# Attention phase: per-quarter transpose and store of the head output, and up-projection weights loaded in ten column slices

A Trainium2 kernel in raw Bass for eight cores, reviewed for correctness before it was run.

## The reference

~~~python
import numpy as np
import jax
import jax.numpy as jnp
def _softmax(x, axis=-1):
    return jax.nn.softmax(x, axis=axis)
def _gelu(x):
    return jax.nn.gelu(x, approximate=True)
def _silu(x):
    return jax.nn.silu(x)
def _sigmoid(x):
    return jax.nn.sigmoid(x)
def _layernorm(x, axis=-1, eps=1e-5):
    m = jnp.mean(x, axis=axis, keepdims=True)
    v = jnp.var(x, axis=axis, keepdims=True)
    return (x - m) / jnp.sqrt(v + eps)
def _scatter_add(tgt, idx, src, axis=0):
    return tgt.at[idx].add(src)
def _segment_sum(src, seg, n):
    return jax.ops.segment_sum(src, seg, n)
kernel_name = 'mk_recurrent_d1_jaxref_2048_70be0d'
def setup_inputs(seed: int = 0):
    np.random.seed(seed)
    _w = jnp.asarray
    def _L0_attn_setup():
        import jax, jax.numpy as jnp
        import numpy as np
        import math
        DIM = 2048
        NH = 16
        Q_RANK = 1536
        KV_RANK = 512
        D_NOPE = 128
        D_ROPE = 64
        D_V = 128
        EPS = 1e-06
        B, S = (2, 2048)
        THETA = 10000.0
        def _rms_norm(x, w):
            return x * jax.lax.rsqrt(jnp.mean(x * x, axis=-1, keepdims=True) + EPS) * w
        def _rope_cos_sin(seq_len, d):
            inv_freq = 1.0 / THETA ** (jnp.arange(0, d, 2, dtype=jnp.float32) / d)
            t = jnp.arange(seq_len, dtype=jnp.float32)
            freqs = jnp.outer(t, inv_freq)
            return (jnp.cos(freqs), jnp.sin(freqs))
        def _apply_rope(x, cos, sin):
            x1 = x[..., 0::2]
            x2 = x[..., 1::2]
            c = cos[None, :, None, :]
            s = sin[None, :, None, :]
            o1 = x1 * c - x2 * s
            o2 = x1 * s + x2 * c
            return jnp.stack([o1, o2], axis=-1).reshape(x.shape)
        if __name__ == '__main__':
            inp = setup_inputs()
            y = jax.jit(reference)(**inp)
            print(y.shape, y.dtype)
        key = jax.random.key(seed)
        ks = jax.random.split(key, 10)
        sd = 0.02
        return {'x': jax.random.normal(ks[0], (B, S, DIM), dtype=jnp.float32), 'wq_down': jax.random.normal(ks[1], (Q_RANK, DIM), dtype=jnp.float32) * sd, 'wq_up': jax.random.normal(ks[2], (NH * D_NOPE, Q_RANK), dtype=jnp.float32) * sd, 'wq_rope': jax.random.normal(ks[3], (NH * D_ROPE, Q_RANK), dtype=jnp.float32) * sd, 'q_norm_w': jnp.ones((Q_RANK,), dtype=jnp.float32), 'wkv_down': jax.random.normal(ks[4], (KV_RANK, DIM), dtype=jnp.float32) * sd, 'kv_norm_w': jnp.ones((KV_RANK,), dtype=jnp.float32), 'wkv_up': jax.random.normal(ks[5], (NH * (D_NOPE + D_V), KV_RANK), dtype=jnp.float32) * sd, 'wk_rope': jax.random.normal(ks[6], (D_ROPE, DIM), dtype=jnp.float32) * sd, 'wo': jax.random.normal(ks[7], (DIM, NH * D_V), dtype=jnp.float32) * sd}
    _L0_attn_in = _L0_attn_setup()
    def _L0_ffn_setup():
        import jax, jax.numpy as jnp
        import numpy as np
        HIDDEN = 2048
        INTER = 5632
        B, S = (2, 2048)
        def _ternary(key, shape):
            return jax.random.randint(key, shape, -1, 2).astype(jnp.float32)
        key = jax.random.key(seed)
        ks = jax.random.split(key, 7)
        x = jax.random.normal(ks[0], (B, S, HIDDEN), dtype=jnp.float32)
        gate_w = _ternary(ks[1], (INTER, HIDDEN))
        up_w = _ternary(ks[2], (INTER, HIDDEN))
        down_w = _ternary(ks[3], (HIDDEN, INTER))
        gate_s = jax.random.uniform(ks[4], (INTER,), minval=0.01, maxval=0.1, dtype=jnp.float32)
        up_s = jax.random.uniform(ks[5], (INTER,), minval=0.01, maxval=0.1, dtype=jnp.float32)
        down_s = jax.random.uniform(ks[6], (HIDDEN,), minval=0.01, maxval=0.1, dtype=jnp.float32)
        return {'x': x, 'gate_w': gate_w, 'up_w': up_w, 'down_w': down_w, 'gate_s': gate_s, 'up_s': up_s, 'down_s': down_s}
    _L0_ffn_in = _L0_ffn_setup()
    _d = {
        "L0_attn_x": _L0_attn_in["x"],
        "L0_attn_wq_down": _L0_attn_in["wq_down"],
        "L0_attn_wq_up": _L0_attn_in["wq_up"],
        "L0_attn_wq_rope": _L0_attn_in["wq_rope"],
        "L0_attn_q_norm_w": _L0_attn_in["q_norm_w"],
        "L0_attn_wkv_down": _L0_attn_in["wkv_down"],
        "L0_attn_kv_norm_w": _L0_attn_in["kv_norm_w"],
        "L0_attn_wkv_up": _L0_attn_in["wkv_up"],
        "L0_attn_wk_rope": _L0_attn_in["wk_rope"],
        "L0_attn_wo": _L0_attn_in["wo"],
        "L0_ffn_gate_w": _L0_ffn_in["gate_w"],
        "L0_ffn_up_w": _L0_ffn_in["up_w"],
        "L0_ffn_down_w": _L0_ffn_in["down_w"],
        "L0_ffn_gate_s": _L0_ffn_in["gate_s"],
        "L0_ffn_up_s": _L0_ffn_in["up_s"],
        "L0_ffn_down_s": _L0_ffn_in["down_s"],
    }
    _x0 = _d["L0_attn_x"]
    _d["L0_attn_x"] = jax.random.normal(jax.random.fold_in(jax.random.key(seed), 1), (4, 4096, 2048), dtype=_x0.dtype)
    del _x0
    return _d
def reference(L0_attn_x, L0_attn_wq_down, L0_attn_wq_up, L0_attn_wq_rope, L0_attn_q_norm_w, L0_attn_wkv_down, L0_attn_kv_norm_w, L0_attn_wkv_up, L0_attn_wk_rope, L0_attn_wo, L0_ffn_gate_w, L0_ffn_up_w, L0_ffn_down_w, L0_ffn_gate_s, L0_ffn_up_s, L0_ffn_down_s):
    def _L0_attn_ref(x, wq_down, wq_up, wq_rope, q_norm_w, wkv_down, kv_norm_w, wkv_up, wk_rope, wo):
        import jax, jax.numpy as jnp
        import numpy as np
        import math
        DIM = 2048
        NH = 16
        Q_RANK = 1536
        KV_RANK = 512
        D_NOPE = 128
        D_ROPE = 64
        D_V = 128
        EPS = 1e-06
        B, S = (2, 2048)
        THETA = 10000.0
        def _rms_norm(x, w):
            return x * jax.lax.rsqrt(jnp.mean(x * x, axis=-1, keepdims=True) + EPS) * w
        def _rope_cos_sin(seq_len, d):
            inv_freq = 1.0 / THETA ** (jnp.arange(0, d, 2, dtype=jnp.float32) / d)
            t = jnp.arange(seq_len, dtype=jnp.float32)
            freqs = jnp.outer(t, inv_freq)
            return (jnp.cos(freqs), jnp.sin(freqs))
        def _apply_rope(x, cos, sin):
            x1 = x[..., 0::2]
            x2 = x[..., 1::2]
            c = cos[None, :, None, :]
            s = sin[None, :, None, :]
            o1 = x1 * c - x2 * s
            o2 = x1 * s + x2 * c
            return jnp.stack([o1, o2], axis=-1).reshape(x.shape)
        if __name__ == '__main__':
            inp = setup_inputs()
            y = jax.jit(reference)(**inp)
            print(y.shape, y.dtype)
        bs, seq_len, _ = x.shape
        q_c = _rms_norm(x @ wq_down.T, q_norm_w)
        q_nope = (q_c @ wq_up.T).reshape(bs, seq_len, NH, D_NOPE)
        q_pe = (q_c @ wq_rope.T).reshape(bs, seq_len, NH, D_ROPE)
        kv_c = _rms_norm(x @ wkv_down.T, kv_norm_w)
        kv_up = (kv_c @ wkv_up.T).reshape(bs, seq_len, NH, D_NOPE + D_V)
        k_nope = kv_up[..., :D_NOPE]
        v = kv_up[..., D_NOPE:]
        k_rope_shared = (x @ wk_rope.T).reshape(bs, seq_len, 1, D_ROPE)
        cos, sin = _rope_cos_sin(seq_len, D_ROPE)
        q_pe = _apply_rope(q_pe, cos, sin)
        k_rope_shared = _apply_rope(k_rope_shared, cos, sin)
        k_rope = jnp.broadcast_to(k_rope_shared, (bs, seq_len, NH, D_ROPE))
        q = jnp.concatenate([q_nope, q_pe], axis=-1)
        k = jnp.concatenate([k_nope, k_rope], axis=-1)
        scale = 1.0 / math.sqrt(D_NOPE + D_ROPE)
        scores = jnp.einsum('bqhd,bkhd->bhqk', q, k) * scale
        causal = jnp.tril(jnp.ones((seq_len, seq_len), dtype=bool))
        scores = jnp.where(causal[None, None], scores, -jnp.inf)
        probs = jax.nn.softmax(scores.astype(jnp.float32), axis=-1).astype(q.dtype)
        out = jnp.einsum('bhqk,bkhd->bqhd', probs, v)
        out = out.reshape(bs, seq_len, NH * D_V)
        return out @ wo.T
    def _L0_ffn_ref(x, gate_w, up_w, down_w, gate_s, up_s, down_s):
        import jax, jax.numpy as jnp
        import numpy as np
        HIDDEN = 2048
        INTER = 5632
        B, S = (2, 2048)
        def _ternary(key, shape):
            return jax.random.randint(key, shape, -1, 2).astype(jnp.float32)
        b, s, h = x.shape
        xf = x.reshape(b * s, h)
        g = jnp.einsum('th,ih->ti', xf, gate_w) * gate_s
        u = jnp.einsum('th,ih->ti', xf, up_w) * up_s
        hdn = jax.nn.silu(g) * u
        out = jnp.einsum('ti,hi->th', hdn, down_w) * down_s
        return out.reshape(b, s, -1)
    x = L0_attn_x
    xn = _layernorm(x, axis=-1)
    s = _L0_attn_ref(xn, L0_attn_wq_down, L0_attn_wq_up, L0_attn_wq_rope, L0_attn_q_norm_w, L0_attn_wkv_down, L0_attn_kv_norm_w, L0_attn_wkv_up, L0_attn_wk_rope, L0_attn_wo)
    g = _silu(_L0_ffn_ref(xn, L0_ffn_gate_w, L0_ffn_up_w, L0_ffn_down_w, L0_ffn_gate_s, L0_ffn_up_s, L0_ffn_down_s))
    x = x + s * g
    return x
~~~

## The kernel before

This version passed the check below.

Parts that the change does not touch are left out, as marked.

~~~python
import math
import numpy as np
import ml_dtypes
from contextlib import ExitStack
import concourse.bass as bass
import concourse.mybir as mybir
from concourse.bass_utils import run_bass_kernel_spmd
F32 = mybir.dt.float32
BF16 = mybir.dt.bfloat16
AF = mybir.ActivationFunctionType
ALU = mybir.AluOpType
AX = mybir.AxisListType
BF = ml_dtypes.bfloat16
B_, S, D = 4, 4096, 2048
NH, DN, DR, DV = 16, 128, 64, 128
QR, KVR, INTER = 1536, 512, 5632
NDC = D // 128
NRQ = QR // 128
NRKV = KVR // 128
NIC = INTER // 128
SCALE = 1.0 / math.sqrt(DN + DR)
EPS_LN, EPS_RMS = 1e-5, 1e-6
NEG = -1.0e30
THETA = 10000.0
OWN = S // 2
NB = OWN // 128
VS = 132
def _own_rows(par):
    return np.concatenate([np.arange(128) + (2 * i + par) * 128 for i in range(NB)])
def _angles(positions):
    invf = THETA ** (-np.arange(0, DR, 2, dtype=np.float64) / DR)
    ang = np.asarray(positions, dtype=np.float64)[None, :] * invf[:, None]
    return np.cos(ang).astype(np.float32), np.sin(ang).astype(np.float32)
def _tiles(mat, rows, cols):
    r, c = mat.shape
    return np.ascontiguousarray(
        mat.reshape(r // rows, rows, c // cols, cols).transpose(2, 1, 0, 3)
        .reshape(c // cols * rows, r // rows * cols))
def _prep(inputs):
    a = lambda x: np.ascontiguousarray(np.asarray(x, dtype=np.float32))
# ... lines 41 to 47 left out
    w["wqr"] = _tiles(wqr[perm].T, 128, 256)
    kvu = a(inputs["L0_attn_wkv_up"]).reshape(NH, DN + DV, KVR)
    qu = a(inputs["L0_attn_wq_up"]).reshape(NH, DN, QR)
    ups = []
    for h in range(NH):
        ups.append(np.concatenate([_tiles(kvu[h, :DN].T, 128, 128), _tiles(kvu[h, DN:].T, 128, 128),
                                   _tiles(qu[h].T, 128, 128)], axis=1))
    w["wup"] = np.concatenate(ups, axis=0)
    w["woP"] = _tiles(a(inputs["L0_attn_wo"]).T, 128, 512)
    w["gateP"] = _tiles(a(inputs["L0_ffn_gate_w"]).T, 128, 128)
    w["upP"] = _tiles(a(inputs["L0_ffn_up_w"]).T, 128, 128)
    w["downP"] = _tiles(a(inputs["L0_ffn_down_w"]).T, 128, 512)
    w["qnw"] = a(a(inputs["L0_attn_q_norm_w"]).reshape(NRQ, 128).T)
    w["kvnw"] = a(a(inputs["L0_attn_kv_norm_w"]).reshape(NRKV, 128).T)
    w["gs"] = a(a(inputs["L0_ffn_gate_s"]).reshape(NIC, 128).T)
    w["us"] = a(a(inputs["L0_ffn_up_s"]).reshape(NIC, 128).T)
    w["ds"] = a(np.broadcast_to(a(inputs["L0_ffn_down_s"])[None, :], (128, D)))
    w["ident16"] = np.eye(128, dtype=BF)
    w["ident32"] = np.eye(128, dtype=np.float32)
    x = np.asarray(inputs["L0_attn_x"], dtype=np.float32)
    maps, metas = [], []
    for c in range(8):
        b, par = c // 2, c % 2
        own, oth = _own_rows(par), _own_rows(1 - par)
        rows = np.concatenate([own, oth])
        m = dict(w)
        m["xk"] = np.ascontiguousarray(x[b][rows])
        cos, sin = _angles(rows)
        m["csk"] = np.ascontiguousarray(np.concatenate([cos, cos, -sin, sin], axis=0))
        m["csq"] = np.ascontiguousarray(np.concatenate([np.tile(cos[:, :OWN], (4, 1)),
                                                        np.tile(sin[:, :OWN], (4, 1))], axis=0))
        q, k = np.arange(128)[:, None], np.arange(128)[None, :]
        tri = np.where(k <= q, 0.0, NEG)
        far = np.full((128, 128), 0.0 if par == 1 else NEG)
        m["mask"] = np.concatenate([tri, far], axis=1).astype(BF)
        maps.append(m)
        metas.append(own)
    return maps, metas
class KB:
    SEMS = (["ph", "p", "v", "a", "g", "qc", "wa0", "wa1", "wa2", "xb0", "xb1", "xb2", "xst0", "xst1", "cs0", "cs1",
             "kst", "qst0", "qst1", "qst2", "qst3", "wr0", "wr1", "wr2", "wr3", "csq",
             "kv0", "kv1", "kv2", "kv3", "kv4", "kv5", "kv6", "kv7", "wu0", "wu1", "qp0", "qp1",
             "ot0", "ot1", "ost0", "ost1", "dcast"]
            + [f"t{i}" for i in range(7)] + [f"xt{z}{t}" for z in range(4) for t in range(2)] + [f"wq{z}" for z in range(6)]
            + ["cc", "cx0", "cx1", "cot", "gw0", "gw1", "dw0", "dw1", "dw2", "wo", "x0", "x1", "out0", "out1"])
    SELF = -1
    COMPUTE = ("ph", "p", "v", "a", "g")
    LATE = ("dcast",)
    def __init__(self):
        self.dry = True
        self.n = {s: 0 for s in self.SEMS}
        self.ms = {}
        self.sh = {}
        self.lastwait = {}
    def inc(self, instr, sem, k=1):
        self.n[sem] += k
        if not self.dry:
            instr.then_inc(self.sh[sem], k)
    def mark(self, key, sem):
        if self.dry:
            self.ms[key] = self.n[sem]
    def due(self, eng, sem, val):
        if val is None or val <= 0:
            return None
        k = (id(eng), sem)
        if self.lastwait.get(k, -1) >= val:
            return None
        self.lastwait[k] = val
        return val
    def wait(self, eng, sem, key):
        if self.dry:
            return
        val = self.n[sem] if key == self.SELF else self.ms.get(key)
        val = self.due(eng, sem, val)
        if val is not None:
            eng.wait_ge(self.sh[sem], val)
    def go(self, eng, make, waits, sem, key=None, k=1):
        if self.dry:
            self.n[sem] += k
            if key is not None:
                self.ms[key] = self.n[sem]
            return
        left = []
        for ws, wk in waits:
            val = self.n[ws] if wk == self.SELF else self.ms.get(wk)
            val = self.due(eng, ws, val)
            if val is not None:
                left.append((ws, val))
        for ws, val in left[:-1]:
            eng.wait_ge(self.sh[ws], val)
# ... lines 138 to 144 left out
class DryEng:
    def __getattr__(self, name):
        return lambda *a, **k: _DryInstr()
def r3(ap2d, nchunks):
    return ap2d.rearrange("p (a f) -> p a f", a=nchunks)
LAG = 6
NX = 3
NP, NPT, NS = 5, 7, 3
BORDER = [15, 0, 14, 1, 13, 2, 12, 3, 11, 4, 10, 5, 9, 6, 8, 7]
def build():
    nc = bass.Bass("TRN2", target_bir_lowering=False)
    dt = lambda name, shape, dtype, kind: nc.dram_tensor(name, shape, dtype, kind=kind).ap()
# ... lines 157 to 164 left out
    wqr_d = dt("wqr", [4 * 128, NRQ * 256], F32, ein)
    wup_d = dt("wup", [NH * 128, 20 * 128], F32, ein)
    wo_d = dt("woP", [4 * 128, NH * 512], F32, ein)
    gate_d = dt("gateP", [NIC * 128, D], F32, ein)
    up_d = dt("upP", [NIC * 128, D], F32, ein)
# ... lines 170 to 180 left out
    qpscr = dt("qpscr", [8 * 128, OWN], BF16, "Internal")
    oscr = dt("oscr", [4 * 128, NH * 512], BF16, "Internal")
    d16 = dt("d16", [4 * 128, NIC * 512], BF16, "Internal")
    wo16 = dt("wo16", [4 * 128, NH * 512], BF16, "Internal")
    kb = KB()
    SELF = KB.SELF
    with ExitStack() as gctx:
        sbt = lambda n, sh, d: gctx.enter_context(nc.sbuf_tensor(n, sh, d))
# ... lines 189 to 191 left out
        mask = sbt("mask_s", [128, 256], BF16)
        scq = sbt("scq", [128, NB], F32)
        for s in KB.SEMS:
            kb.sh[s] = gctx.enter_context(nc.semaphore("sem_" + s))
        blk = gctx.enter_context(nc.Block())
        on = {"sync": blk.sync, "gpsimd": blk.gpsimd, "tensor": blk.tensor,
              "vector": blk.vector, "scalar": blk.scalar}
        own_sem = {"sync": None, "gpsimd": "g", "tensor": "p", "vector": "v", "scalar": "a"}
        phase_idx = [0]
        def run_phase(sections):
            def wrap(name, fn):
                def g(e):
                    if not kb.dry and phase_idx[0]:
                        e.wait_ge(kb.sh["ph"], 5 * phase_idx[0])
                    pre = dict(kb.n)
                    fn(e)
                    for s_ in KB.SEMS:
                        if s_ not in KB.COMPUTE and s_ not in KB.LATE and kb.n[s_] != pre[s_]:
                            kb.wait(e, s_, SELF)
                    if own_sem[name]:
# ... lines 212 to 226 left out
        sbr = lambda n, sh, d: rctx.enter_context(nc.sbuf_tensor(n, sh, d))
        qraw = sbr("qraw", [128, NRQ * OWN], BF16)
        kro = sbr("kro", [128, S], BF16)
        with ExitStack() as ctx:
            sb = lambda n, sh, d: ctx.enter_context(nc.sbuf_tensor(n, sh, d))
            ps = lambda n, sh, d: ctx.enter_context(nc.psum_tensor(n, sh, d))
# ... lines 233 to 256 left out
            CSEQ = [8, 9, 0, 10, 1, 11, 2, 12, 3, 13, 4, 14, 5, 15, 6, 7]
            NC = len(CSEQ)
            LNS = 2 * NC
# ... lines 260 to 288 left out
            EV = sched()
# ... lines 290 to 347 left out
            def a_gp(e):
                H = NDC * KVR // 2
# ... lines 350 to 354 left out
                H = NDC * 256
# ... lines 356 to 360 left out
                for ev_ in EV:
                    if ev_[0] == "job":
# ... lines 363 to 374 left out
                        if r == 2:
                            for t in range(2):
                                kb.wait(e, f"xt{n % 4}{t}", f"a_xt_{n}_{t}")
                            c = CSEQ[n]
                            dst = r3(xnscr[(c // 2) * 128:(c // 2 + 1) * 128, :], NDC)
# ... lines 380 to 392 left out
            def a_tensor(e):
# ... lines 394 to 397 left out
                for ev_ in EV:
                    if ev_[0] == "job":
                        _, n, job = ev_
                        if n != seen_chunk:
                            for t in range(2):
                                kb.wait(e, f"xt{n % 4}{t}", f"a_xt_{n}_{t}")
                            seen_chunk = n
                        if job[0] == "q":
                            kb.wait(e, f"wq{job[1]}", f"a_wq_{job[1]}")
                        if job[0] == "kv":
                            kb.wait(e, "v", f"a_ka_{n - 2}")
# ... lines 409 to 413 left out
                        X = xt[n % 4]
                        for z in range(1 if job[0] == "kr" else 2):
                            for dc in range(NDC):
# ... lines 417 to 419 left out
                                elif job[0] == "kr":
                                    wt = wkr[:, dc * 128:(dc + 1) * 128]
                                else:
                                    k0 = job[1] * NDC * 256 + dc * 256 + z * 128
                                    wt = wqd[:, k0:k0 + 128]
# ... lines 425 to 429 left out
                    elif ev_[0] in ("kb", "qc"):
# ... lines 431 to 433 left out
                        if ev_[0] == "kb":
                            kb.wait(e, "g", f"a_kadd_{n}")
                            mm_ = e.matmul(ps_st[:, 0:256], ones[:], acck[1][:, 0:256], start=True, stop=True)
                        else:
                            kb.wait(e, "g", f"a_add_{n}_5")
                            for tt in range(2):
# ... lines 440 to 444 left out
                        kb.mark(f"a_{ev_[0]}_{n}", "p")
            def newton(e, n, tag, cols, out_ap, mul):
                u, w, r0, t2 = (c_[:] for c_ in cols)
                kb.go(e, lambda: e.tensor_tensor(t2, r0, r0, ALU.mult), [("a", f"a_r0_{tag}_{n}"), ("v", SELF)], "v")
                kb.go(e, lambda: e.tensor_tensor(t2, t2, u, ALU.mult), [("v", SELF)], "v")
                kb.go(e, lambda: e.tensor_scalar(t2, t2, -0.5 * mul, 1.5 * mul, ALU.mult, ALU.add), [("v", SELF)], "v")
                kb.go(e, lambda: e.tensor_tensor(out_ap, r0, t2, ALU.mult), [("v", SELF)], "v", f"a_rs_{tag}_{n}")
            def a_vec(e):
                kb.go(e, lambda: e.memset(ones[:], 1.0), [], "v", "a_ones")
                kb.go(e, lambda: e.memset(kro[64:128, :], 0.0), [], "v")
                for ev_ in EV:
                    if ev_[0] == "L1":
# ... lines 457 to 463 left out
                        kb.go(e, lambda: e.bn_aggr(mv[sl][:], st6[sl][:]), [("v", SELF)], "v")
                        kb.go(e, lambda: e.tensor_scalar(ln[sl][:, 0:1], mv[sl][:, 1:2], EPS_LN, None,
                                                         ALU.add, ALU.bypass), [("v", SELF)], "v")
                        kb.go(e, lambda: e.reciprocal(ln[sl][:, 1:2], ln[sl][:, 0:1]),
# ... lines 468 to 480 left out
                    elif ev_[0] == "job":
# ... lines 482 to 484 left out
                        if job[0] == "q":
                            kb.wait(e, "qc", "a_consts")
                            r = job[1]
                            dst = r3(qraw[:], NRQ)[:, 2 * r:2 * r + 2, c * 256:(c + 1) * 256]
                            wt = qnw[:, 2 * r:2 * r + 2].unsqueeze(2).broadcast_to([128, 2, 256])
                            kb.go(e, lambda: e.tensor_tensor(dst, r3(bk[:], 2), wt, ALU.mult),
                                  [("a", f"a_sq_{n}_q_{r}")], "v", f"a_ev_{(n,) + job}")
                        elif job[0] == "kr":
# ... lines 493 to 499 left out
                    elif ev_[0] in ("kb", "qc"):
                        n = ev_[1]
                        u, w, dim, N = ((nu, nr, KVR, 256) if ev_[0] == "kb" else (sqc[0], sqc[1], QR, 2))
                        kb.go(e, lambda: e.tensor_scalar(u[:], ps_st[:, 0:N], 1.0 / dim, EPS_RMS,
                                                         ALU.mult, ALU.add),
# ... lines 505 to 524 left out
            def a_scalar(e):
                for ev_ in EV:
# ... lines 527 to 531 left out
                    elif ev_[0] == "L2":
                        _, n, t = ev_
                        tt = n * 2 + t
                        if tt >= 2:
                            pn, pt = (tt - 2) // 2, tt % 2
                            kb.wait(e, f"xt{pn % 4}{pt}", f"a_xt_{pn}_{pt}")
                        kb.go(e, lambda: e.activation(xn[tt % 2][:], xb[tt % NX][:], AF.Identity,
                                                      bias=ln[tt % NX][:, 5:6], scale=ln[tt % NX][:, 4:5]),
                              [("v", f"a_ln_{n}_{t}")], "a", f"a_xn_{n}_{t}")
                    elif ev_[0] == "job":
                        _, n, job = ev_
                        if job[0] == "kr":
                            continue
                        nm, r = job
                        bk = bank(n, job)
                        if nm == "kv":
                            dst = acck[r]
                            w_ = [("p", f"a_kb_{n - 1}")]
                        elif r == 0:
                            dst = accq
                            w_ = [("p", f"a_qc_{q_prev[n]}")]
                        else:
                            dst = sq[r % 2]
                            w_ = [("g", sq_prev[(n, r)])]
                        kb.go(e, lambda: e.activation(dst[:], bk[:], AF.Square),
                              w_ + [("p", f"a_mm_{n}_{job}")], "a", f"a_sq_{n}_{nm}_{r}")
                    elif ev_[0] in ("kb", "qc"):
                        n = ev_[1]
                        w, r0 = (nr, nr) if ev_[0] == "kb" else (sqc[1], sqc[2])
                        kb.go(e, lambda: e.activation(r0[:], w[:], AF.Sqrt),
                              [("v", f"a_w1_{ev_[0]}_{n}")], "a", f"a_r0_{ev_[0]}_{n}")
            run_phase([("sync", a_sync), ("gpsimd", a_gp), ("tensor", a_tensor),
                       ("vector", a_vec), ("scalar", a_scalar)])
        bctx = gctx.enter_context(ExitStack())
        sbb = lambda n, sh, d: bctx.enter_context(nc.sbuf_tensor(n, sh, d))
        kvcn = sbb("kvcn", [128, NRKV * S], BF16)
        wup = [sbb(f"wup{i}", [128, 20 * 128], BF16) for i in range(2)]
        def load_wup(e, h):
            kb.inc(e.dma_start(out=wup[h % 2][:], in_=wup_d[h * 128:(h + 1) * 128, :]), f"wu{h % 2}", 16)
            kb.mark(f"b_wu_{h}", f"wu{h % 2}")
        with ExitStack() as ctx:
            sb = lambda n, sh, d: ctx.enter_context(nc.sbuf_tensor(n, sh, d))
            ps = lambda n, sh, d: ctx.enter_context(nc.psum_tensor(n, sh, d))
            wqr = [sb(f"wqr{i}", [128, NRQ * 256], BF16) for i in range(4)]
            cq = sb("cq", [128, OWN], F32)
            sn = sb("sn", [128, OWN], F32)
            rp = [[sb(f"rp{i}_{j}", [128, 512], F32) for j in range(4)] for i in range(2)]
            qst = [[sb(f"qst{i}_{z}", [128, 512], BF16) for z in range(2)] for i in range(2)]
            ps_r = [ps(f"ps_r{i}", [128, 512], F32) for i in range(6)]
            def r_sync(e):
                kb.inc(e.dma_start(out=cq[:], in_=csq_d[0:128, :]), "csq", 16)
                kb.inc(e.dma_start(out=sn[:], in_=csq_d[128:256, :]), "csq", 16)
                kb.mark("r_cs", "csq")
                for c in range(8):
                    kb.inc(e.dma_start(out=r3(kvcn[:], NRKV)[:, :, c * 512:(c + 1) * 512],
                                       in_=r3(kvscr[c * 128:(c + 1) * 128, :], NRKV)), f"kv{c}", 16)
                    kb.mark(f"r_kv_{c}", f"kv{c}")
            def r_gp(e):
                for hg in range(4):
                    kb.inc(e.dma_start(out=wqr[hg][:], in_=wqr_d[hg * 128:(hg + 1) * 128, :]), f"wr{hg}", 16)
                    kb.mark(f"r_w_{hg}", f"wr{hg}")
                    if hg < 2:
                        load_wup(e, hg)
                for hg in range(4):
                    for c in range(4):
                        u = hg * 4 + c
                        kb.wait(e, f"qst{(u % 2) * 2}", f"r_st_{u - 2}_0")
                        kb.wait(e, f"qst{(u % 2) * 2 + 1}", f"r_st_{u - 2}_1")
                        R = rp[u % 2]
# ... lines 601 to 618 left out
            def r_vec(e):
                kb.wait(e, "csq", "r_cs")
                for hg in range(4):
                    for c in range(4):
                        u = hg * 4 + c
                        R = rp[u % 2]
                        cc, ss = cq[:, c * 512:(c + 1) * 512], sn[:, c * 512:(c + 1) * 512]
                        E, O = ps_r[(u % 3) * 2], ps_r[(u % 3) * 2 + 1]
# ... lines 627 to 644 left out
        with ExitStack() as ctx:
            sb = lambda n, sh, d: ctx.enter_context(nc.sbuf_tensor(n, sh, d))
            ps = lambda n, sh, d: ctx.enter_context(nc.psum_tensor(n, sh, d))
            kk = [sb(f"kk{i}", [128, S], BF16) for i in range(2)]
            vv = [sb(f"vv{i}", [128, 32 * VS], BF16) for i in range(2)]
            qn = [sb(f"qn{i}", [128, OWN], BF16) for i in range(2)]
            qp = [sb(f"qp{i}", [128, OWN], BF16) for i in range(2)]
            pp = [sb(f"pp{i}", [128, 1024], BF16) for i in range(NP)]
            pt = [sb(f"pt{i}", [128, 1024], BF16) for i in range(NPT)]
            ost = [sb(f"ost{i}", [128, OWN], BF16) for i in range(2)]
            ot = [sb(f"ot{i}", [128, OWN], BF16) for i in range(2)]
            oacc = [sb(f"oacc{i}", [128, VS], F32) for i in range(4)]
            nmx = [sb(f"nmx{i}", [128, 1], F32) for i in range(8)]
            bia = [sb(f"bia{i}", [128, 1], F32) for i in range(8)]
            fac = [sb(f"fac{i}", [128, 1], F32) for i in range(8)]
            linv = [sb(f"linv{i}", [128, 1], F32) for i in range(4)]
            ps_s = [ps(f"ps_s{i}", [128, 1024], F32) for i in range(NS)]
            ps_o = [ps(f"ps_o{i}", [128, 512], F32) for i in range(2)]
            UNITS = []
            for h in range(NH):
                for oi, i in enumerate(BORDER):
                    ns = i // 4 + 1
                    for s_ in range(ns):
                        UNITS.append((h, i, s_, ns, h * NB + oi))
            NU = len(UNITS)
            PER_H = NU // NH
            PIECES = []
            for c in range(2):
                PIECES += [("q", 2 * c), ("k", 2 * c), ("k", 2 * c + 4), ("v", 2 * c), ("v", 2 * c + 4)]
            NPC = len(PIECES)
            AT = {}
            for k in range(NPC):
                AT.setdefault(LAG + 2 + k * (PER_H - LAG - 2) // NPC, []).append(k)
            LASTU = {h: (h + 1) * PER_H - 1 for h in range(NH)}
            def width(i, s_, ns):
                return 512 if s_ < ns - 1 else 128 * (i % 4 + 1)
            def steps():
                ev = [("piece", 0, k) for k in range(NPC)]
                for n in range(NU + LAG + 1):
                    if n >= LAG + 1:
                        ev.append(("merge", n - LAG - 1))
                    if n < NU:
                        ev.append(("S", n))
                    if n >= LAG and n - LAG < NU:
                        ev.append(("PV", n - LAG))
                    if n < NU and UNITS[n][0] + 1 < NH:
                        ev += [("piece", UNITS[n][0] + 1, k) for k in AT.get(n % PER_H, [])]
                return ev
            EV = steps()
            ring, freed = {}, []
            for ev_ in EV:
                if ev_[0] in ("S", "piece"):
                    ring[ev_] = len(freed)
                    freed.append(f"b_exp_{ev_[1]}" if ev_[0] == "S" else f"b_ue_{ev_[1]}_{ev_[2]}")
            def buf(ev_):
                return ps_s[ring[ev_] % NS]
            def emptied(ev_):
                k = ring[ev_] - NS
                return freed[k] if k >= 0 else None
            def b_sync(e):
                ot_next = 0
                for n in range(NU + LAG + 5):
                    if n < NU:
                        h, i, s_, ns, _ = UNITS[n]
                        w2 = 2 * width(i, s_, ns)
                        kb.wait(e, "a", f"b_exp_{n}")
                        kb.wait(e, "p", f"b_pv_{n - NPT}")
                        s_t = f"t{n % NPT}"
                        kb.inc(e.dma_start_transpose(out=r3(pt[n % NPT][:, 0:w2], w2 // 128),
                                                     in_=pp[n % NP][:, 0:w2]), s_t, 16)
                        kb.mark(f"b_t_{n}", s_t)
                    if ot_next < NH and n >= LASTU[ot_next] + LAG + 4:
                        h = ot_next
                        kb.wait(e, "g", f"b_on_{h * NB + NB - 1}")
                        kb.wait(e, f"ost{h % 2}", f"b_ost_{h - 2}")
                        kb.inc(e.dma_start_transpose(out=r3(ot[h % 2][:], NB), in_=ost[h % 2][:]), f"ot{h % 2}", 16)
                        kb.mark(f"b_ot_{h}", f"ot{h % 2}")
                        ot_next += 1
            def b_gp(e):
                for i in range(2):
                    kb.go(e, lambda: e.memset(qp[i][64:128, :], 0.0), [("g", SELF)], "g")
                    kb.go(e, lambda: e.memset(r3(vv[i][:], 32)[:, :, 128:129], 1.0), [("g", SELF)], "g", "b_init")
                def load_qp(h):
                    for z in range(2):
                        row = ((h // 4) * 2 + z) * 128 + 32 * (h % 4)
                        kb.inc(e.dma_start(out=qp[h % 2][z * 32:(z + 1) * 32, :],
                                           in_=qpscr[row:row + 32, :]), f"qp{h % 2}", 16)
                    kb.mark(f"b_qp_{h}", f"qp{h % 2}")
                load_qp(0)
                load_qp(1)
                def store_o(h):
                    kb.wait(e, f"ot{h % 2}", f"b_ot_{h}")
                    dst = oscr.rearrange("(g p) (h f) -> p g h f", p=128, h=NH)
                    kb.inc(e.dma_start(out=dst[:, :, h, :], in_=r3(ot[h % 2][:], 4)), f"ost{h % 2}", 16)
                    kb.mark(f"b_ost_{h}", f"ost{h % 2}")
                for h in range(NH):
                    for oi, i in enumerate(BORDER):
                        row = h * NB + oi
                        if oi == 0:
                            kb.wait(e, f"ot{h % 2}", f"b_ot_{h - 2}")
                        kb.go(e, lambda: e.tensor_scalar(ost[h % 2][:, i * 128:(i + 1) * 128],
                                                         oacc[row % 4][:, 0:128], linv[row % 4][:], None,
                                                         ALU.mult, ALU.bypass),
                              [("g", SELF), ("v", f"b_li_{row}")], "g", f"b_on_{row}")
                        if oi == 1 and h + 2 < NH:
                            kb.wait(e, "p", f"b_pc_{h}_{NPC - 1}")
                            load_wup(e, h + 2)
                        if oi == 2 and 1 <= h and h + 1 < NH:
                            kb.wait(e, "p", f"b_s_{LASTU[h - 1]}")
                            load_qp(h + 1)
                        if oi == 6 and h >= 1:
                            store_o(h - 1)
                store_o(NH - 1)
            def b_tensor(e):
                for c in range(8):
                    kb.wait(e, f"kv{c}", f"r_kv_{c}")
                for ev_ in EV:
                    if ev_[0] == "piece":
                        _, h, k = ev_
                        kind, c0 = PIECES[k]
                        kb.wait(e, f"wu{h % 2}", f"b_wu_{h}")
                        kb.wait(e, "a", emptied(ev_))
                        W = wup[h % 2]
                        for z in range(2):
                            c = c0 + z
                            bk = buf(ev_)[:, z * 512:(z + 1) * 512]
                            if kind == "q":
                                for r in range(NRQ):
                                    mm_ = e.matmul(bk, W[:, (8 + r) * 128:(9 + r) * 128],
                                                   qraw[:, r * OWN + c * 512:r * OWN + (c + 1) * 512],
                                                   start=(r == 0), stop=(r == NRQ - 1))
                            elif kind == "k":
                                for r in range(NRKV):
                                    mm_ = e.matmul(bk, W[:, r * 128:(r + 1) * 128],
                                                   kvcn[:, r * S + c * 512:r * S + (c + 1) * 512],
                                                   start=(r == 0), stop=(r == NRKV - 1))
                            else:
                                for u in range(4):
                                    for r in range(NRKV):
                                        k0 = r * S + (c * 4 + u) * 128
                                        mm_ = e.matmul(bk[:, u * 128:(u + 1) * 128], kvcn[:, k0:k0 + 128],
                                                       W[:, (4 + r) * 128:(5 + r) * 128],
                                                       start=(r == 0), stop=(r == NRKV - 1))
                        kb.inc(mm_, "p")
                        kb.mark(f"b_pc_{h}_{k}", "p")
                    elif ev_[0] == "S":
                        n = ev_[1]
                        h, i, s_, ns, _ = UNITS[n]
                        w = width(i, s_, ns)
                        if n % PER_H == 0:
                            kb.wait(e, "a", f"b_ue_{h}_{NPC - 1}")
# ... lines 796 to 798 left out
                        P = r3(buf(ev_)[:], 2)
                        diag = s_ == ns - 1
                        qs = slice(i * 128, (i + 1) * 128)
                        ks = [slice(z * OWN + s_ * 512, z * OWN + s_ * 512 + w) for z in range(2)]
                        for z in range(2):
                            e.matmul(P[:, z, 0:w], qn[h % 2][:, qs], kk[h % 2][:, ks[z]],
# ... lines 805 to 814 left out
                    elif ev_[0] == "PV":
                        n = ev_[1]
                        h, i, s_, ns, _ = UNITS[n]
                        w = width(i, s_, ns)
                        kb.wait(e, f"t{n % NPT}", f"b_t_{n}")
                        kb.wait(e, "v", f"b_mg_{n - 2}")
                        nt = w // 128
                        V = r3(vv[h % 2][:], 32)
                        for j in range(2 * nt):
                            kt = (j // nt) * NB + s_ * 4 + j % nt
                            mm_ = e.matmul(ps_o[n % 2][:, 0:129], pt[n % NPT][:, j * 128:(j + 1) * 128],
                                           V[:, kt, 0:129], start=(j == 0), stop=(j == 2 * nt - 1))
                        kb.inc(mm_, "p")
                        kb.mark(f"b_pv_{n}", "p")
            def b_vec(e):
                for ev_ in EV:
                    if ev_[0] == "S":
                        n = ev_[1]
                        h, i, s_, ns, _ = UNITS[n]
                        w = width(i, s_, ns)
                        kb.wait(e, "a", f"b_exp_{n - 7}")
                        kb.go(e, lambda: e.tensor_reduce(nmx[n % 8][:], r3(buf(ev_)[:], 2)[:, :, 0:w],
                                                         AX.XY, ALU.max, negate=True),
                              [("p", f"b_s_{n}")], "v")
                        if s_ == 0:
                            kb.go(e, lambda: e.tensor_scalar(bia[n % 8][:], nmx[n % 8][:], scq[:, i:i + 1],
                                                             None, ALU.mult, ALU.bypass),
                                  [("v", SELF)], "v", f"b_bia_{n}")
                        else:
                            kb.go(e, lambda: e.tensor_scalar(bia[n % 8][:], nmx[n % 8][:], scq[:, i:i + 1],
                                                             bia[(n - 1) % 8][:], ALU.mult, ALU.min),
                                  [("v", SELF)], "v", f"b_bia_{n}")
                    elif ev_[0] == "merge":
                        n = ev_[1]
                        h, i, s_, ns, row = UNITS[n]
                        A = oacc[row % 4]
                        O = ps_o[n % 2]
                        if s_ == 0:
                            kb.wait(e, "g", f"b_on_{row - 4}")
                            kb.go(e, lambda: e.tensor_copy(A[:, 0:129], O[:, 0:129]),
                                  [("p", f"b_pv_{n}")], "v", f"b_mg_{n}")
                        else:
                            kb.go(e, lambda: e.scalar_tensor_tensor(A[:, 0:129], A[:, 0:129], fac[n % 8][:],
                                                                    O[:, 0:129], ALU.mult, ALU.add),
                                  [("p", f"b_pv_{n}"), ("a", f"b_fac_{n}"), ("v", SELF)], "v", f"b_mg_{n}")
                        if s_ == ns - 1:
                            kb.go(e, lambda: e.reciprocal(linv[row % 4][:], A[:, 128:129]),
                                  [("v", SELF)], "v", f"b_li_{row}")
            def b_scalar(e):
                for ev_ in EV:
                    if ev_[0] == "S":
                        n = ev_[1]
                        h, i, s_, ns, _ = UNITS[n]
                        w = width(i, s_, ns)
                        if n >= NP:
                            kb.wait(e, f"t{(n - NP) % NPT}", f"b_t_{n - NP}")
                        kb.go(e, lambda: e.activation(r3(pp[n % NP][:, 0:2 * w], 2),
                                                      r3(buf(ev_)[:], 2)[:, :, 0:w], AF.Exp,
                                                      bias=bia[n % 8][:], scale=scq[:, i:i + 1]),
                              [("v", f"b_bia_{n}")], "a", f"b_exp_{n}")
# ... lines 875 to 879 left out
                    elif ev_[0] == "piece":
                        _, h, k = ev_
                        kind, c = PIECES[k]
                        if k == 0 and h >= 2:
                            kb.wait(e, "p", f"b_pv_{LASTU[h - 2]}")
                        if kind == "q":
                            dst, src = qn[h % 2][:, c * 512:(c + 2) * 512], buf(ev_)[:]
                        elif kind == "k":
                            dst, src = kk[h % 2][:, c * 512:(c + 2) * 512], buf(ev_)[:]
                        else:
                            dst, src = r3(vv[h % 2][:], 32)[:, c * 4:(c + 2) * 4, 0:128], r3(buf(ev_)[:], 8)
                        kb.go(e, lambda: e.activation(dst, src, AF.Copy), [("p", f"b_pc_{h}_{k}")], "a",
                              f"b_ue_{h}_{k}")
            run_phase([("sync", b_sync), ("gpsimd", b_gp), ("tensor", b_tensor),
# ... lines 894 to 896 left out
        with ExitStack() as ctx:
            sb = lambda n, sh, d: ctx.enter_context(nc.sbuf_tensor(n, sh, d))
            ps = lambda n, sh, d: ctx.enter_context(nc.psum_tensor(n, sh, d))
            hdn = sb("hdn", [128, NIC * 1024], BF16)
            xc = [sb(f"xc{i}", [128, NDC * 512], BF16) for i in range(2)]
            oc = sb("oc", [128, NH * 512], BF16)
            gw = [sb(f"gw{i}", [128, D], BF16) for i in range(2)]
            uw = [sb(f"uw{i}", [128, D], BF16) for i in range(2)]
# ... lines 905 to 913 left out
            NGU = NIC * 2
            def c_sync(e):
# ... lines 916 to 921 left out
                q = 0
                kb.wait(e, "dcast", "c_cast")
                for g in range(4):
                    kb.wait(e, "p", f"c_wo_{g - 1}_3")
# ... lines 926 to 933 left out
                    for db in range(4):
                        for pc in range(11):
# ... lines 936 to 941 left out
                            if pc == 2:
                                kb.wait(e, "p", f"c_wo_{g}_{db - 1}" if db else f"c_wo_{g - 1}_3")
                                kb.inc(e.dma_start(out=wo[:], in_=wo16[db * 128:(db + 1) * 128, :]), "wo", 16)
                                kb.mark(f"c_wol_{g}_{db}", "wo")
# ... lines 946 to 1106 left out
_BUILD_CACHE = {}
# ... lines 1108 to 1118 left out
~~~

## The change

The head output used to be transposed as one 2048-column DMA and stored as one DMA after the whole head had finished. It is now cut into four 512-column quarters. Two of them leave in the middle of the head, because the block order `BORDER` completes quarters 3 and 0 after eight rows. The prefetch of `wup` for head h+2 is spread over ten 256-column DMAs, one per row, so that no single large transfer delays the probability transposes. Each quarter of `ot` and `ost` gets its own semaphore for each buffer parity.

~~~diff
--- before.py
+++ after.py
@@ -86,10 +86,10 @@
 class KB:
     SEMS = (["ph", "p", "v", "a", "g", "qc", "wa0", "wa1", "wa2", "xb0", "xb1", "xb2", "xst0", "xst1", "cs0", "cs1",
              "kst", "qst0", "qst1", "qst2", "qst3", "wr0", "wr1", "wr2", "wr3", "csq",
              "kv0", "kv1", "kv2", "kv3", "kv4", "kv5", "kv6", "kv7", "wu0", "wu1", "qp0", "qp1",
-             "ot0", "ot1", "ost0", "ost1", "dcast"]
-            + [f"t{i}" for i in range(7)] + [f"xt{z}{t}" for z in range(4) for t in range(2)] + [f"wq{z}" for z in range(6)]
+             "dcast"]
+            + [f"t{i}" for i in range(7)] + [f"{k}{z}{q}" for k in ("ot", "ost") for z in range(2) for q in range(4)] + [f"xt{z}{t}" for z in range(4) for t in range(2)] + [f"wq{z}" for z in range(6)]
             + ["cc", "cx0", "cx1", "cot", "gw0", "gw1", "dw0", "dw1", "dw2", "wo", "x0", "x1", "out0", "out1"])
     SELF = -1
     COMPUTE = ("ph", "p", "v", "a", "g")
     LATE = ("dcast",)
@@ -565,10 +565,11 @@
         bctx = gctx.enter_context(ExitStack())
         sbb = lambda n, sh, d: bctx.enter_context(nc.sbuf_tensor(n, sh, d))
         kvcn = sbb("kvcn", [128, NRKV * S], BF16)
         wup = [sbb(f"wup{i}", [128, 20 * 128], BF16) for i in range(2)]
-        def load_wup(e, h):
-            kb.inc(e.dma_start(out=wup[h % 2][:], in_=wup_d[h * 128:(h + 1) * 128, :]), f"wu{h % 2}", 16)
+        def load_wup(e, h, part=None):
+            cols = slice(0, 2560) if part is None else slice(part * 256, (part + 1) * 256)
+            kb.inc(e.dma_start(out=wup[h % 2][:, cols], in_=wup_d[h * 128:(h + 1) * 128, cols]), f"wu{h % 2}", 16)
             kb.mark(f"b_wu_{h}", f"wu{h % 2}")
         with ExitStack() as ctx:
             sb = lambda n, sh, d: ctx.enter_context(nc.sbuf_tensor(n, sh, d))
             ps = lambda n, sh, d: ctx.enter_context(nc.psum_tensor(n, sh, d))
@@ -675,8 +676,12 @@
             AT = {}
             for k in range(NPC):
                 AT.setdefault(LAG + 2 + k * (PER_H - LAG - 2) // NPC, []).append(k)
             LASTU = {h: (h + 1) * PER_H - 1 for h in range(NH)}
+            LASTROW = {}
+            for n, (h, i, s_, ns, row) in enumerate(UNITS):
+                LASTROW[h, row - h * NB] = n
+            QUARTERS = {3: (7, 4), 0: (7, 7), 2: (15, 4), 1: (15, 7)}
             def width(i, s_, ns):
                 return 512 if s_ < ns - 1 else 128 * (i % 4 + 1)
             def steps():
                 ev = [("piece", 0, k) for k in range(NPC)]
@@ -701,10 +706,13 @@
             def emptied(ev_):
                 k = ring[ev_] - NS
                 return freed[k] if k >= 0 else None
             def b_sync(e):
-                ot_next = 0
-                for n in range(NU + LAG + 5):
+                turn = {}
+                for h in range(NH):
+                    for q, (oi, late) in QUARTERS.items():
+                        turn.setdefault(LASTROW[h, oi] + LAG + late, []).append((h, q))
+                for n in range(NU + LAG + 8):
                     if n < NU:
                         h, i, s_, ns, _ = UNITS[n]
                         w2 = 2 * width(i, s_, ns)
                         kb.wait(e, "a", f"b_exp_{n}")
@@ -712,15 +720,14 @@
                         s_t = f"t{n % NPT}"
                         kb.inc(e.dma_start_transpose(out=r3(pt[n % NPT][:, 0:w2], w2 // 128),
                                                      in_=pp[n % NP][:, 0:w2]), s_t, 16)
                         kb.mark(f"b_t_{n}", s_t)
-                    if ot_next < NH and n >= LASTU[ot_next] + LAG + 4:
-                        h = ot_next
-                        kb.wait(e, "g", f"b_on_{h * NB + NB - 1}")
-                        kb.wait(e, f"ost{h % 2}", f"b_ost_{h - 2}")
-                        kb.inc(e.dma_start_transpose(out=r3(ot[h % 2][:], NB), in_=ost[h % 2][:]), f"ot{h % 2}", 16)
-                        kb.mark(f"b_ot_{h}", f"ot{h % 2}")
-                        ot_next += 1
+                    for h, q in turn.get(n, []):
+                        kb.wait(e, "g", f"b_on_{h * NB + QUARTERS[q][0]}")
+                        kb.wait(e, f"ost{h % 2}{q}", f"b_ost_{h - 2}_{q}")
+                        cols = slice(q * 512, (q + 1) * 512)
+                        kb.inc(e.dma_start_transpose(out=r3(ot[h % 2][:, cols], 4), in_=ost[h % 2][:, cols]), f"ot{h % 2}{q}", 16)
+                        kb.mark(f"b_ot_{h}_{q}", f"ot{h % 2}{q}")
             def b_gp(e):
                 for i in range(2):
                     kb.go(e, lambda: e.memset(qp[i][64:128, :], 0.0), [("g", SELF)], "g")
                     kb.go(e, lambda: e.memset(r3(vv[i][:], 32)[:, :, 128:129], 1.0), [("g", SELF)], "g", "b_init")
@@ -731,31 +738,35 @@
                                            in_=qpscr[row:row + 32, :]), f"qp{h % 2}", 16)
                     kb.mark(f"b_qp_{h}", f"qp{h % 2}")
                 load_qp(0)
                 load_qp(1)
-                def store_o(h):
-                    kb.wait(e, f"ot{h % 2}", f"b_ot_{h}")
-                    dst = oscr.rearrange("(g p) (h f) -> p g h f", p=128, h=NH)
-                    kb.inc(e.dma_start(out=dst[:, :, h, :], in_=r3(ot[h % 2][:], 4)), f"ost{h % 2}", 16)
-                    kb.mark(f"b_ost_{h}", f"ost{h % 2}")
+                def store_o(h, quarters):
+                    for q in quarters:
+                        kb.wait(e, f"ot{h % 2}{q}", f"b_ot_{h}_{q}")
+                        kb.inc(e.dma_start(out=oscr[q * 128:(q + 1) * 128, h * 512:(h + 1) * 512],
+                                           in_=ot[h % 2][:, q * 512:(q + 1) * 512]), f"ost{h % 2}{q}", 16)
+                        kb.mark(f"b_ost_{h}_{q}", f"ost{h % 2}{q}")
                 for h in range(NH):
                     for oi, i in enumerate(BORDER):
                         row = h * NB + oi
                         if oi == 0:
-                            kb.wait(e, f"ot{h % 2}", f"b_ot_{h - 2}")
+                            for q in range(4):
+                                kb.wait(e, f"ot{h % 2}{q}", f"b_ot_{h - 2}_{q}")
                         kb.go(e, lambda: e.tensor_scalar(ost[h % 2][:, i * 128:(i + 1) * 128],
                                                          oacc[row % 4][:, 0:128], linv[row % 4][:], None,
                                                          ALU.mult, ALU.bypass),
                               [("g", SELF), ("v", f"b_li_{row}")], "g", f"b_on_{row}")
-                        if oi == 1 and h + 2 < NH:
+                        if 1 <= oi <= 10 and h + 2 < NH:
                             kb.wait(e, "p", f"b_pc_{h}_{NPC - 1}")
-                            load_wup(e, h + 2)
+                            load_wup(e, h + 2, oi - 1)
                         if oi == 2 and 1 <= h and h + 1 < NH:
                             kb.wait(e, "p", f"b_s_{LASTU[h - 1]}")
                             load_qp(h + 1)
                         if oi == 6 and h >= 1:
-                            store_o(h - 1)
-                store_o(NH - 1)
+                            store_o(h - 1, (2, 1))
+                        if oi == 14:
+                            store_o(h, (3, 0))
+                store_o(NH - 1, (2, 1))
             def b_tensor(e):
                 for c in range(8):
                     kb.wait(e, f"kv{c}", f"r_kv_{c}")
                 for ev_ in EV:
~~~

## The check

The check is the build for the chip, then a run in the instruction-level simulator with its race detector on. The run must end, and the outputs must be finite and agree with the reference within bounds. The ways it can end:

A. it passes
B. a data race: two accesses to the same memory (SBUF, PSUM or DRAM) that nothing orders, a PSUM bank conflict among them
C. a semaphore race: a wait that different increments can meet, or an increment or clear that is not ordered with a wait and can change what the wait sees
D. deadlock or hang: instructions wait on each other for ever, whether the build finds the cycle, the simulator stops, or the run times out
E. NaN or inf turns up in an output or on the way
F. wrong values: finite, but they differ from the reference by more than the check allows
G. a read of memory that was never written or still holds another tile's data, or an access out of bounds
H. the build refuses the kernel: no space, an operand or instruction that the hardware rules do not allow, or a check of the builder such as low-precision accumulation
I. the chip stops the program with an error

## The review, before the run

**Quarter readiness.** `BORDER` places i = 15, 0, 14, 1, 13, 2, 12, 3 at oi 0 to 7. These are exactly blocks 12–15 (quarter 3) and 0–3 (quarter 0). Blocks 4–11 follow by oi 15. `QUARTERS` gates quarters 3 and 0 on oi 7, and quarters 2 and 1 on oi 15. The `b_on` operations chain on `("g", SELF)`, so the value for oi 7 covers every earlier row. Later GpSimd writes go to columns 512–1535, disjoint from the quarters in flight.

**Reuse of `ost`.** At oi 0, GpSimd waits for all four `b_ot_{h-2}_{q}` before overwriting. Safe.

**Reuse of `ot`.** Each transpose waits for `b_ost_{h-2}_{q}` on its own quarter semaphore. Each store waits for `b_ot_{h}_{q}`. Increments two heads apart on one semaphore are therefore ordered through the opposite engine, so no wait can be met by a stranger.

**Deadlock, the place that deserves the least trust.** The units per row in `BORDER` order are 4,1,4,1,4,1,4,1,3,2,3,2,3,2,3,2, which is 40 per head. With `base` as the head's first unit, `LASTROW[h,7]` is base+19 and `LASTROW[h,15]` is base+39.
- Sync issues quarters 3 and 0 at steps base+29 and base+32. Row 7's merge is at step base+26, so everything it needs comes from earlier steps.
- Sync issues quarters 2 and 1 at base+49 and base+52. Row 15's merge is at base+46.
- `store_o(h, (3, 0))` sits after row 14, whose merge is at base+44. Both transposes were issued by base+32.
- `store_o(h - 1, (2, 1))` sits after row 6, whose merge is at base+25. Its transposes were issued at base+9 and base+12.
- The last sync turn is NU−1+13 = NU+12. `range(NU + LAG + 8)` ends at NU+13, so no quarter is dropped.

**Weight slices.** oi 1 to 10 gives parts 0 to 9, and 10 × 256 = 2560 columns, the full `wup` row. In the dry pass `b_wu_{h}` is overwritten by each part, so TensorE waits for the total after part 9: 16+160 = 176 for head 2. No reader waits on an intermediate value, so sharing one semaphore among ten DMAs is sound. Part 0 comes after the wait for `b_pc_{h}_{NPC - 1}`, so old weights are no longer being read and TensorE has already consumed its earlier wait. Part 9 is issued after row 10's merge at base+34. The first piece that needs it is at base+48.

**Store layout.** The old view gave `oscr[g*128+p, h*512+f] = ot[p, g*512+f]`. The new slices give the same mapping with g = q. The transpose acts per 128-column block, so splitting it keeps block positions.

**DMA legality.** A 512-column source into `[128, 4, 128]` is a form already used for `pt` when w2 is 512. Offsets are multiples of 1024 bytes, above the 32-byte alignment that the Trainium skill (DMA: Bandwidth & Descriptors) asks of DMA transposes. All phase-B transposes issue from sync, so there is one transposing stream. The casting weight loads stay on GpSimd.

**Semaphores.** The list grows from 78 to 90 names, under 256. The new names are in `SEMS` and not in `LATE`, so the phase-end loop drains them. The old names are gone from every shown use. An omitted phase-C use would break the build, but that phase has its own names.

**PSUM, numerics, uninitialised reads.** PSUM use and arithmetic are unchanged. Every stored quarter is fully written by the transpose that the store waits for.

What remains is unseen code and the precision of the race detector on disjoint column ranges. The version before already kept adjacent heads' stores to interleaved `oscr` columns unordered, and it passed.

Chances: A 91%, B 2%, C 2%, D 2%, E 0.3%, F 1%, G 0.7%, H 0.8%, I 0.2%.

Forecast: A

## The result

The version passed the check. It also gave the right result on a Trainium2 chip.

## An earlier try

An earlier version of this change failed with a semaphore race:

~~~text
SemaphoreRace: SP (I-7149) waits for semaphore $144 sem_ost2 >= 224, which can be met by Pool (I-7943) (incremented it to 224) and also by Pool (I-7983) (incremented it to 240): on hardware the wait may pass after either.
~~~

From that version to this one:

~~~diff
--- before.py
+++ after.py
@@ -81,20 +81,20 @@
         far = np.full((128, 128), 0.0 if par == 1 else NEG)
         m["mask"] = np.concatenate([tri, far], axis=1).astype(BF)
         maps.append(m)
         metas.append(own)
     return maps, metas
 class KB:
     SEMS = (["ph", "p", "v", "a", "g", "qc", "wa0", "wa1", "wa2", "xb0", "xb1", "xb2", "xst0", "xst1", "cs0", "cs1",
              "kst", "qst0", "qst1", "qst2", "qst3", "wr0", "wr1", "wr2", "wr3", "csq",
              "kv0", "kv1", "kv2", "kv3", "kv4", "kv5", "kv6", "kv7", "wu0", "wu1", "qp0", "qp1",
-             "ot0", "ot1", "ot2", "ot3", "ost0", "ost1", "ost2", "ost3", "dcast"]
-            + [f"t{i}" for i in range(7)] + [f"xt{z}{t}" for z in range(4) for t in range(2)] + [f"wq{z}" for z in range(6)]
+             "dcast"]
+            + [f"t{i}" for i in range(7)] + [f"{k}{z}{q}" for k in ("ot", "ost") for z in range(2) for q in range(4)] + [f"xt{z}{t}" for z in range(4) for t in range(2)] + [f"wq{z}" for z in range(6)]
             + ["cc", "cx0", "cx1", "cot", "gw0", "gw1", "dw0", "dw1", "dw2", "wo", "x0", "x1", "out0", "out1"])
     SELF = -1
     COMPUTE = ("ph", "p", "v", "a", "g")
     LATE = ("dcast",)
     def __init__(self):
         self.dry = True
         self.n = {s: 0 for s in self.SEMS}
         self.ms = {}
         self.sh = {}
@@ -717,46 +717,46 @@
                         w2 = 2 * width(i, s_, ns)
                         kb.wait(e, "a", f"b_exp_{n}")
                         kb.wait(e, "p", f"b_pv_{n - NPT}")
                         s_t = f"t{n % NPT}"
                         kb.inc(e.dma_start_transpose(out=r3(pt[n % NPT][:, 0:w2], w2 // 128),
                                                      in_=pp[n % NP][:, 0:w2]), s_t, 16)
                         kb.mark(f"b_t_{n}", s_t)
                     for h, q in turn.get(n, []):
                         kb.wait(e, "g", f"b_on_{h * NB + QUARTERS[q][0]}")
-                        kb.wait(e, f"ost{q}", f"b_ost_{h - 2}_{q}")
+                        kb.wait(e, f"ost{h % 2}{q}", f"b_ost_{h - 2}_{q}")
                         cols = slice(q * 512, (q + 1) * 512)
-                        kb.inc(e.dma_start_transpose(out=r3(ot[h % 2][:, cols], 4), in_=ost[h % 2][:, cols]), f"ot{q}", 16)
-                        kb.mark(f"b_ot_{h}_{q}", f"ot{q}")
+                        kb.inc(e.dma_start_transpose(out=r3(ot[h % 2][:, cols], 4), in_=ost[h % 2][:, cols]), f"ot{h % 2}{q}", 16)
+                        kb.mark(f"b_ot_{h}_{q}", f"ot{h % 2}{q}")
             def b_gp(e):
                 for i in range(2):
                     kb.go(e, lambda: e.memset(qp[i][64:128, :], 0.0), [("g", SELF)], "g")
                     kb.go(e, lambda: e.memset(r3(vv[i][:], 32)[:, :, 128:129], 1.0), [("g", SELF)], "g", "b_init")
                 def load_qp(h):
                     for z in range(2):
                         row = ((h // 4) * 2 + z) * 128 + 32 * (h % 4)
                         kb.inc(e.dma_start(out=qp[h % 2][z * 32:(z + 1) * 32, :],
                                            in_=qpscr[row:row + 32, :]), f"qp{h % 2}", 16)
                     kb.mark(f"b_qp_{h}", f"qp{h % 2}")
                 load_qp(0)
                 load_qp(1)
                 def store_o(h, quarters):
                     for q in quarters:
-                        kb.wait(e, f"ot{q}", f"b_ot_{h}_{q}")
+                        kb.wait(e, f"ot{h % 2}{q}", f"b_ot_{h}_{q}")
                         kb.inc(e.dma_start(out=oscr[q * 128:(q + 1) * 128, h * 512:(h + 1) * 512],
-                                           in_=ot[h % 2][:, q * 512:(q + 1) * 512]), f"ost{q}", 16)
-                        kb.mark(f"b_ost_{h}_{q}", f"ost{q}")
+                                           in_=ot[h % 2][:, q * 512:(q + 1) * 512]), f"ost{h % 2}{q}", 16)
+                        kb.mark(f"b_ost_{h}_{q}", f"ost{h % 2}{q}")
                 for h in range(NH):
                     for oi, i in enumerate(BORDER):
                         row = h * NB + oi
                         if oi == 0:
                             for q in range(4):
-                                kb.wait(e, f"ot{q}", f"b_ot_{h - 2}_{q}")
+                                kb.wait(e, f"ot{h % 2}{q}", f"b_ot_{h - 2}_{q}")
                         kb.go(e, lambda: e.tensor_scalar(ost[h % 2][:, i * 128:(i + 1) * 128],
                                                          oacc[row % 4][:, 0:128], linv[row % 4][:], None,
                                                          ALU.mult, ALU.bypass),
                               [("g", SELF), ("v", f"b_li_{row}")], "g", f"b_on_{row}")
                         if 1 <= oi <= 10 and h + 2 < NH:
                             kb.wait(e, "p", f"b_pc_{h}_{NPC - 1}")
                             load_wup(e, h + 2, oi - 1)
                         if oi == 2 and 1 <= h and h + 1 < NH:
                             kb.wait(e, "p", f"b_s_{LASTU[h - 1]}")
~~~

## Which parts matter

Each of these was run through the same check:

- the change without its part at lines 744 to 744 (from `kb.wait(e, f"ot{h % 2}", f"b_ot_{h - 2}")`) of the kernel before: passed the check

## Why

**Store completion, the place an earlier try broke.** SP may rewrite a quarter of `ot[h % 2]` only after the store from two heads earlier has read it:

`kb.wait(e, f"ost{h % 2}{q}", f"b_ost_{h - 2}_{q}")`

The earlier try named this semaphore `f"ost{q}"`, so both parities shared it. Each head adds 16, in head order. The 224 in `SP (I-7149) waits for semaphore $144 sem_ost2 >= 224` is therefore the 14th store, that of head 13, and the waiter is the transpose for head 15. The increment to 240 is head 14's store.

Pool issues head 14's quarter-2 store at oi 6 of head 15. Nothing makes it wait for head 13's store first, so both can be in flight while SP waits. The Trainium skill (DMA: Bandwidth & Descriptors) says a DMA's 16 arrives as separate engine completions. Part of head 14's count could therefore stand in for part of head 13's.

With parity in the name, the next store on `ost12` after head 13's is head 15's. That store waits for head 15's transpose, which SP issues only after its wait on head 13's store. The loop is closed, and this version passed.

**Reuse of `ost`.** GpSimd overwrites `ost[h % 2]` at oi 0 of head h. The order comes from `kb.wait(e, f"ot{h % 2}{q}", f"b_ot_{h}_{q}")` inside `store_o`. For head h−2, Pool passes it at oi 14 of head h−2 and at oi 6 of head h−1, both earlier in its own program.

At oi 0 the value has already been waited for, and `if self.lastwait.get(k, -1) >= val:` drops the wait. The run with the old line 744 agrees. Its key `b_ot_{h - 2}` is no longer marked, `self.ms.get(key)` gives None, no wait is emitted, and the check passed.

**Transposes against row writes.** `QUARTERS = {3: (7, 4), 0: (7, 7), 2: (15, 4), 1: (15, 7)}` fits `BORDER`: rows oi 0 to 7 are blocks 15, 0, 14, 1, 13, 2, 12, 3. Gating quarter 2 or 1 on row 7 would have read blocks not yet written for this head (not run).

**Progress.** SP reaches quarters 3 and 0 at base+29 and base+32, after row 7's merge at base+26. The other two come at base+49 and base+52, after base+46. `range(NU + LAG + 8)` ends at NU+13, and the last turn is NU+12. With the old bound, NU+LAG+5, the last step would be NU+10: quarter 2 of head 15, at NU+9, would still be issued, but the transpose of quarter 1, at NU+12, would not, and the final `store_o` would be left without that quarter's data (not run).

**Weight slices.** Ten DMAs share one `wu` semaphore, but every wait shown on it is for a total after whole loads, 176 for head 2. The next loads on that semaphore follow `kb.wait(e, "p", f"b_pc_{h}_{NPC - 1}")`, which TensorE reaches after its own `wu` wait. A wait for each slice on this shared count would have the earlier try's shape (not run).

**Not settled.** By the code, the earlier try shares the semaphore name between parities for all four `ost` quarters and for earlier heads too. The message names one instance and does not say why that one. Splitting `ot` by parity looks unnecessary: SP's `b_on` wait already places each transpose after Pool's previous `store_o` wait on that quarter. That variant was not run.

## On a chip

This version also gave the right result on a Trainium2 chip, which covers the timing of that run only. The Trainium skill (DMA: Bandwidth & Descriptors) says that two transposing DMA streams in flight together can corrupt each other silently. In the attention code shown, every transpose issues from `b_sync`, so there is one stream there.

## The review in hindsight

The forecast was right. The step that decided it was the paragraph on reuse of `ot`: "Increments two heads apart on one semaphore are therefore ordered through the opposite engine, so no wait can be met by a stranger." In the earlier try, consecutive increments on one `ost` semaphore were one head apart, and these waits did not order them. The review took the distance of two heads as given and did not name the parity in the semaphore name that provides it. It nevertheless gave the title of least trusted place to deadlock.

There are two real flaws.

- "At oi 0, GpSimd waits for all four `b_ot_{h-2}_{q}` before overwriting" credits a wait that is not emitted. `store_o` has already waited for the same values and `due` drops the repeat. The conclusion holds, but through another line.
- "An omitted phase-C use would break the build" is too strong. An increment on a removed name would raise a key error, but a wait on an unmarked key returns from `ms.get` as None and disappears. The run with the old line 744 shows such a stale wait passing without complaint.

## What to carry to other kernels

When semaphores are re-indexed, ask which DMAs on each one can be in flight together. Cutting a buffer into parts adds an index; where it replaces the double-buffer index in a semaphore's name, check what orders the consecutive DMAs on that semaphore. For a wait on the total of several DMAs, check that the next batch on that semaphore cannot start before the wait has passed. In a helper that looks up wait values by key, find out what an unmarked key or a repeated value does, because a wait in the source may emit nothing.
